# A change to a kernel

A Trainium2 kernel in raw Bass. Each change is traced through the code before it is run; then its result is given, and at the end why.

## The inputs

The reference program's inputs, by name, type and shape:

~~~text
L0_attn_x: float32 [2, 1024, 128]
L0_attn_Wq: float32 [128, 128]
L0_attn_Wk: float32 [128, 128]
L0_attn_Wv: float32 [128, 128]
L0_attn_Wo: float32 [128, 128]
L0_attn_lq1: float32 [4]
L0_attn_lk1: float32 [4]
L0_attn_lq2: float32 [4]
L0_attn_lk2: float32 [4]
L0_attn_rms_w: float32 [8]
L0_ffn_W_r: float32 [128, 128]
L0_ffn_W_k: float32 [128, 128]
L0_ffn_W_v: float32 [128, 128]
L0_ffn_mu_r: float32 [128]
L0_ffn_mu_k: float32 [128]
~~~

## The kernel

This version passes the check below. Parts that the changes do not touch are left out, as marked.

~~~python
import math
from contextlib import ExitStack
import concourse.bass as bass
from concourse import mybir
F32 = mybir.dt.float32
BF16 = mybir.dt.bfloat16
ALU = mybir.AluOpType
ACT = mybir.ActivationFunctionType
AX = mybir.AxisListType
P = 128
BANK = 512
HEADS = 16
D = P // HEADS // 2
VW = 2 * D
SUBS = 4
PAIR = 2
# ... lines 17 to 27 left out
MAX_UNITS = [
# ... lines 29 to 38 left out
NU = len(MAX_UNITS)
MSLOTS = 4
# ... lines 41 to 54 left out
NSEL = sum(map(len, DIAG))
SEL_BY = [sum(map(len, DIAG[: k + 1])) for k in range(NQ)]
BLOCKS_OF = [(0, 3), (1, 2)]
def sum_pieces(k):
    pieces = []
    for c, kb, col, w in QUADS[k]:
        first = 4 - w // P
        for ab, own in enumerate(BLOCKS_OF):
            blocks = [q for q in own if q >= first]
            if blocks:
# ... lines 65 to 76 stand in the diff
SUMS_SLOT = ex_slot(TURN_AT, 1) + 1
MAXIMA_SLOT = ex_slot(MAXIMA_AT, 1) + 1
RING = ex_slot(NQ - 1, 1) + 1
assert RING % EX_BANKS == 0
TILE_AT = {ex_slot(b, i): 2 * b + i for b in range(NQ) for i in range(2)}
def wait(eng, sem, value):
    if isinstance(value, int) and value <= 0:
        return
    eng.wait_ge(sem, value)
def build(nc, x, Wq, Wk, Wv, Wo, lq1, lk1, lq2, lk2, rms_w, W_r, W_k, W_v, mu_r, mu_k, out):
    B, S, _ = x.shape
    NB = S // P
    NT = B * NB
    NCH = NT * P // BANK
    GPB = 2 * HEADS // SUBS
    NG = B * GPB
    NSUB = NG * SUBS
    NPAIR = NSUB // PAIR
# ... lines 95 to 97 left out
    w_bounce = nc.dram_tensor("w_bounce", (HEADS, VW), F32, kind="Internal").ap()
# ... lines 99 to 104 left out
    HEAD = 2 * SUBS * D
# ... lines 106 to 108 left out
    with ExitStack() as ctx:
        def sb(name, shape, dt=F32):
            return ctx.enter_context(nc.sbuf_tensor(name, shape, dt))
# ... lines 112 to 135 left out
        q_chunks = sb("q_chunks", [STRIP - FILL, SUBS], BF16)
        k_chunks = sb("k_chunks", [STRIP - FILL, SUBS], BF16)
        q_fills = sb("q_fills", [STRIP - FILL, NB, SUBS, STRIP], BF16)
        k_fills = sb("k_fills", [STRIP - FILL, NB, SUBS, STRIP], BF16)
        mask_zero = sb("mask_zero", [P, SUBS, P], BF16)
        mask = sb("mask", [P, SUBS, P], BF16)
        pick = sb("pick", [P, SUBS, P], BF16)
        parts = [[sb(f"part_{w}{a}", [P, B, S], BF16) for a in range(3)] for w in "qk"]
        rest = sb("rest", [P, 4, BANK])
        v_all = sb("v_all", [P, NG * NB * 2 * VW])
        v_grp = [sb(f"v_grp{i}", [P, NB, 2, STRIP + VPAD]) for i in range(2)]
        qm = [sb(f"qm{i}", [P, S], BF16) for i in range(2)]
        km = [sb(f"km{i}", [P, S], BF16) for i in range(2)]
        qe = [sb(f"qe{i}", [P, S], BF16) for i in range(2)]
        ke = [sb(f"ke{i}", [P, S], BF16) for i in range(2)]
        max_strips, exp_strips = slice(PAIR * STRIP, P), slice(0, PAIR * STRIP)
        part_max = [sb(f"part_max{i}", [P, PAIR, NB * MSLOTS]) for i in range(2)]
        row_max = sb("row_max", [P, PAIR * NB])
        turn_max = sb("turn_max", [P, P // (PAIR * NB), PAIR * NB], BF16)
        max_rows = sb("max_rows", [2 * PAIR * NB, P], BF16)
# ... lines 156 to 164 stand in the diff
        sq4 = sb("sq4", [P, NB * 2, 4])
        sq2 = sb("sq2", [P, NB * 2, 2])
        sq1 = sb("sq1", [P, NB * 2])
        sq_eps = sb("sq_eps", [P, NB * 2])
        r_rms = sb("r_rms", [P, NB * 2])
        eps_tile = sb("eps_tile", [P, NB * 2])
        attn_n = sb("attn_n", [P, NB * NG * 2 * VW])
        ex = ctx.enter_context(nc.psum_tensor("ex", [P, EX_BANKS, BANK], F32))
        acc = ctx.enter_context(nc.psum_tensor("acc", [P, BANK], F32))
        mx = [ctx.enter_context(nc.psum_tensor(f"mx{i}", [P, 2, BANK], F32)) for i in range(2)]
# ... lines 175 to 179 left out
        pairs = o_scaled[:].rearrange("p (a s x) w -> p a s (x w)", s=2, x=4)
        attn_chunks = attn[:].rearrange("p (h i b c) w -> p c b h i w", h=2, i=2, b=2)
        r_rms_chunks = r_rms[:].rearrange("p (h i b c) -> p c b h i", h=2, i=2, b=2).unsqueeze(5)\
            .broadcast_to([P, 2, 2, 2, 2, VW])
        attn_blocks = attn_n[:].rearrange("p (c q n h w) -> p n c h q w", c=2, q=NB // 2, n=NG, h=2)
        half_pairs = o_scaled[:].rearrange("p (a s b c) w -> p c a s b w", s=2, b=2, c=2)
        attn_halves = attn[:].rearrange("p (a b c) w -> p c a b w", b=2, c=2)
        def attn_out(n, c, ab):
            first, last = BLOCKS_OF[ab]
            return attn_blocks[:, n, c, :, first:last + 1:last - first, :]
        def mx_of(n, pr, m):
            return mx[(m + pr) % 2]
        names = """x_in0 x_in1 wqk_in wv_in w_in small_in bounce_in rms_in
                   ident fills_set fills_in mask_set vpad_set xcol_set
                   xt_done xt_copied_a xt_copied_d proj_done hi_done rest_done mid_done lo_done
                   v_done v_copied_a v_copied_d wt_done mu_ready wt_scaled lam_dots lam_exped lam_done rms_done
                   rows_head rows_b0 rows_b1 qkm_in0 qkm_in1 qke_in0 qke_in1 max_rows_in v_grp_set parts_set
                   max_scored maxed combined max_split max_turned max_copied
# ... lines 198 to 205 stand in the diff
        s_qke = [s["qke_in0"], s["qke_in1"]]
        def pair_of_chunks(t):
            return t[:].rearrange("p b t -> p (b t)").bitcast(F32).rearrange("p (c t) -> p c t", c=2)
        attnT, k_relu, k_act = map(pair_of_chunks, parts[0])
        r_tanh, z0 = map(pair_of_chunks, parts[1][0:2])
        y = xT[:].rearrange("p (t c) -> p t c", t=NT)
        z = y
        res = v_all[:].rearrange("p (t c) -> p t c", t=NT)
        st1 = sb("st1", [P, NT, 6])
        mv1 = sb("mv1", [P, NT, 2])
# ... lines 216 to 219 left out
        st2 = sb("st2", [P, NT, 6])
        mv2 = sb("mv2", [P, NT, 2])
        ve2 = sb("ve2", [P, NT])
        rs2 = sb("rs2", [P, NT])
        nm2 = sb("nm2", [P, NT])
        shift2 = sb("shift2", [P, NT])
        minus_half = sb("minus_half", [P, NB * 2])
        block = ctx.enter_context(nc.Block())
        def load_max_rows(sp, n, pr):
            wait(sp, s["max_scored"], NU * (n - 1))
            sp.dma_start(qm[pr][max_strips, :], q_pair[n]).then_inc(s_qkm[pr], 16)
            sp.dma_start(km[pr][max_strips, :], k_pair[n]).then_inc(s_qkm[pr], 16)
        def load_exp_rows(sp, n, pr):
            wait(sp, s["scored"], 2 * NQ * (n - 1))
            sp.dma_start(qe[pr][exp_strips, :], q_pair[n]).then_inc(s_qke[pr], 16)
            sp.dma_start(ke[pr][exp_strips, :], k_pair[n]).then_inc(s_qke[pr], 16)
        def place_maxima(sp, n, pr, visit):
            wait(sp, s_qke[pr], ROW_LOADS * (visit + 1))
            wait(sp, s["max_copied"], n + 1)
            for e in range(2):
                sp.dma_start(qe[pr][FILL + e:PAIR * STRIP:STRIP, :].rearrange("j (q t) -> j q t", t=P),
                             max_rows[PAIR * NB * e:PAIR * NB * (e + 1), :]).then_inc(s["max_rows_in"], 16)
# ... lines 242 to 251 left out
        def _(sp):
            sp.dma_start(x_tok[:, 0:NB, :], x_tiles[:, 0:NB, :]).then_inc(s["x_in0"], 16)
            sp.dma_start(x_tok[:, NB:NT, :], x_tiles[:, NB:NT, :]).then_inc(s["x_in1"], 16)
# ... lines 255 to 257 left out
            def fill_rows(b, done):
                subs = slice(NSUB // B * b, NSUB // B * (b + 1))
                for target, fill in ((q_rows, q_fill), (k_rows, k_fill)):
                    sp.dma_start(target[subs, FILL:STRIP, :],
                                 fill.unsqueeze(0).broadcast_to([NSUB // B, STRIP - FILL, S])).then_inc(done, 16)
# ... lines 263 to 265 left out
            for i, m in enumerate((mu_r, mu_k)):
                sp.dma_start(mu[:, i:i + 1], m.unsqueeze(1)).then_inc(s["small_in"], 16)
# ... lines 268 to 283 left out
            def pair(n, pr, g):
                if not isinstance(n, int) or n + 3 < NPAIR:
                    load_max_rows(sp, n + 3, 1 - pr)
                if not isinstance(n, int) or n + 1 < NPAIR:
                    place_maxima(sp, n + 1, 1 - pr, g + pr)
                if not isinstance(n, int) or n + 2 < NPAIR:
# ... lines 290 to 305 left out
            sp.dma_start(rms_col[:], w_bounce.rearrange("h w -> (h w)").unsqueeze(1)).then_inc(s["rms_in"], 16)
            sp.wait_ge(s["rows_b1"], 16 * (2 + 2 * len(TERMS)))
            with sp.Fori(1, NG // 2 - 1) as i:
                group(2 * i)
                group(2 * i + 1)
            group(NG - 2)
            group(NG - 1)
            for c in range(NCH):
                sp.wait_ge(s["out_ready"], c + 1)
                if c == NCH - 1:
                    sp.wait_ge(s["rest_ready"], 1)
# ... lines 317 to 319 left out
        def value_place(ch):
            b, kb = ch // 2, ch % 2 * 4
            return v_all[:].rearrange("p (b g k w) -> p b k g w", b=B, g=GPB, k=NB)[:, b, kb:kb + 4]
        v_view = v_all[:].rearrange("p (n k h w) -> p n k h w", n=NG, k=NB, h=2)
        @block.gpsimd
        def _(pool):
# ... lines 326 to 339 left out
            for i, (t, op, fill, base, by_row, by_chunk) in enumerate(fill_steps):
                pool.wait_ge(s["fills_set"], i + 2)
                pool.affine_select(out=t[:], in_=t[:], compare_op=op, fill=fill, base=base,
                                   pattern=[[by_chunk, SUBS]], channel_multiplier=by_row).then_inc(s["fills_set"], 1)
            for i, (t, chunks) in enumerate(((q_fills, q_chunks), (k_fills, k_chunks))):
                for h in range(2):
                    pool.wait_ge(s["fills_set"], 5 + 2 * i + h)
                    pool.tensor_copy(t[:, NB // 2 * h:NB // 2 * (h + 1)],
                                     chunks[:].unsqueeze(1).unsqueeze(3)
                                     .broadcast_to([STRIP - FILL, NB // 2, SUBS, STRIP])).then_inc(s["fills_set"], 1)
            for j in range(SUBS):
                rows = slice(STRIP * j, STRIP * (j + 1))
                pool.wait_ge(s["ident"], 5)
                wait(pool, s["mask_set"], 2 * j)
                pool.affine_select(out=mask[rows], in_=mask_zero[rows], compare_op=ALU.is_ge, fill=NEG, base=0,
                                   pattern=[[STRIP, SUBS], [-1, P]], channel_multiplier=1).then_inc(s["mask_set"], 1)
                pool.wait_ge(s["mask_set"], 2 * j + 1)
                pool.affine_select(out=pick[rows], in_=mask_zero[rows], compare_op=ALU.not_equal, fill=1.0, base=0,
                                   pattern=[[STRIP, SUBS], [-1, P]], channel_multiplier=1).then_inc(s["mask_set"], 1)
            pool.wait_ge(s["mask_set"], 2 * SUBS)
# ... lines 360 to 362 left out
            for i in range(2):
                pool.memset(v_grp[i][:, :, :, VPAD + VW:VPAD + VW + 1], 1.0).then_inc(s["vpad_set"], 1)
            pool.memset(x1T[:, :, 0:1], 0.0).then_inc(s["xcol_set"], 1)
            pool.memset(minus_half[:], -0.5).then_inc(s["half_set"], 1)
            pool.memset(eps_tile[:], VW * RMS_EPS).then_inc(s["half_set"], 1)
            pool.wait_ge(s["half_set"], 2)
            pool.wait_ge(s["vpad_set"], 4)
            def stage_values(n, par):
                if not isinstance(n, int) or n > 1:
                    pool.wait_ge(s["summed"], 2 * NQ * (n - 1)).then_inc(s["values_seen"], 1)
                pool.tensor_copy(v_grp[par][:, :, :, VPAD:VPAD + VW], v_view[:, n]).then_inc(s["v_grp_set"], 1)
            pool.wait_ge(s["v_copied_d"], 2)
            pool.wait_ge(s["v_copied_a"], 2)
            stage_values(0, 0)
# ... lines 377 to 408 stand in the diff
                                           ALU.mult).then_inc(s["attn_ready"], 1)
            def pair(g, par, pr):
                n = 2 * g + pr
                for k in range(NQ):
                    if DIAG[k]:
                        pool.wait_ge(s["exped"], 2 * NQ * n + 2 * k + 2).then_inc(s["quad_seen"], 1)
                    for col in DIAG[k]:
                        e = e_buf[:, k, :, col:col + P]
                        pool.affine_select(out=e, in_=e, compare_op=ALU.is_ge, fill=0.0, base=0,
                                           pattern=[[0, PAIR], [1, P]], channel_multiplier=-1)\
# ... lines 419 to 421 left out
                    if (pr, k) == (1, 2) and not (isinstance(g, int) and g + 1 >= NG):
                        stage_values(g + 1, 1 - par)
                    if isinstance(g, int) and g == NG - 1:
                        for stage, arg in beside.get((pr, k), []):
                            stage(arg)
                    if (pr, k) == (1, NORM_AT_LAST if isinstance(g, int) and g == NG - 1 else 2) \
                            and not (isinstance(g, int) and g == 0):
                        normalise(g - 1, 1 - par)
                        if isinstance(g, int) and g == NG - 1:
                            place_attn(g - 1)
            def group(g, par):
                pair(g, par, 0)
                pair(g, par, 1)
            def root_half(c):
                pool.wait_ge(s["half_steps"], 7 * c + 7)
                pool.tensor_tensor(r_rms[:, c::2], sq_eps[:, c::2], minus_half[:, c::2], ALU.pow)\
                    .then_inc(s["half_rooted"], 1)
            def root(ch, ve, rs, stats, rooted):
                pool.wait_ge(stats, 9 * ch + 9)
                tiles = slice(4 * ch, 4 * ch + 4)
                pool.tensor_tensor(rs[:, tiles], ve[:, tiles], minus_half[:, tiles], ALU.pow).then_inc(rooted, 1)
            def root_and_shift(ch, ve, rs, neg_mean, shift, stats, rooted, shifted):
                root(ch, ve, rs, stats, rooted)
                pool.wait_ge(rooted, ch + 1)
                tiles = slice(4 * ch, 4 * ch + 4)
                pool.tensor_tensor(shift[:, tiles], rs[:, tiles], neg_mean[:, tiles], ALU.mult).then_inc(shifted, 1)
            def root1(ch):
# ... lines 449 to 455 stand in the diff
                group(2 * i, 0)
                group(2 * i + 1, 1)
            group(NG - 2, 0)
            group(NG - 1, 1)
            for stage, arg in ((root_half, 1), (root1, 2), (root1, 3), (root2, 1), (root2, 2), (root2, 3)):
                stage(arg)
        @block.tensor
        def _(pe):
            def max_unit(g, pr, m):
# ... lines 465 to 467 left out
                if m == 0:
                    wait(pe, s_qkm[pr], ROW_LOADS * (g + 1))
                wait(pe, s["maxed"], NU * n + m - 1)
# ... lines 471 to 478 left out
                for c in range(4 if masked else 0):
                    for jj in range(PAIR):
# ... lines 481 to 483 left out
                        cols = mask[rows, c, own].unsqueeze(1).broadcast_to([STRIP, 4, STRIP])
# ... lines 485 to 488 left out
            def place_free(n, at):
                at -= EX_BANKS
                while True:
# ... lines 492 to 495 left out
                    if at in TILE_AT:
                        wait(pe, s["exped"], 2 * NQ * n + TILE_AT[at] + 1)
                        return
                    if at == SUMS_SLOT and not (isinstance(n, int) and n == 0):
                        wait(pe, s["o_stored"], n)
                        return
                    if at == MAXIMA_SLOT and not (isinstance(n, int) and n == NPAIR - 1):
                        wait(pe, s["max_copied"], n + 2)
                        return
                    at -= EX_BANKS
            def turn_maxima(n, bank):
                pe.wait_ge(s["max_split"], n + 1)
                pe.transpose(ex[:, bank, :].bitcast(BF16)[:, 0:P],
                             turn_max[:].rearrange("p e r -> p (e r)"), identb[:]).then_inc(s["max_turned"], 1)
            def score_burst(g, pr, b):
                n = 2 * g + pr
                if b == 0:
                    wait(pe, s_qke[pr], ROW_LOADS * (g + 1))
# ... lines 514 to 525 left out
            def sum_burst(g, par, pr, k):
                n = 2 * g + pr
                alone = isinstance(n, int) and n == NPAIR - 1
                if k == 0:
                    pe.wait_ge(s["v_grp_set"], g + 1)
                    wait(pe, s["acc_copied"], n)
# ... lines 532 to 534 left out
                for c, kb, ab, i, cols in sum_pieces(k):
# ... lines 536 to 539 left out
                    for jj in range(PAIR):
                        strip = slice(STRIP * (2 * jj + ab), STRIP * (2 * jj + ab + 1))
                        v = v_grp[par][:, kb, pr, shift:shift + STRIP]
# ... lines 543 to 550 left out
            def turn_sums(count, pr, turned):
                pe.wait_ge(s["acc_copied"], count)
                for i in range(2):
                    last = pe.transpose(turned[:, P * i:P * (i + 1)], o_rows[pr][:, P * i:P * (i + 1)], identf[:])
# ... lines 555 to 559 left out
            def project_qk(m):
                ch = m // 2
                wait(pe, s["rest_done"], m - 3)
# ... lines 563 to 598 left out
            pe.wait_ge(s["mask_set"], 2 * SUBS)
            pe.wait_ge(s["parts_set"], 3)
            for u in range(NU + EARLY):
                if u == 1:
                    pe.wait_ge(s["v_copied_a"], 2)
                max_unit(0, u // NU, u % NU)
                if u == 4:
                    pe.wait_ge(s["rest_done"], 2 * NCH)
                    turn_weights()
                if u == NU + 3:
                    turn_maxima(0, 2)
            pe.wait_ge(s["wt_scaled"], 1)
            attn_tiles = attn_n[:].rearrange("p (q b e) -> p b q e", q=NB, b=B)
# ... lines 612 to 618 stand in the diff
                    t = 4 * ch + i
                    last = pe.transpose(main[ch][:, P * i:P * (i + 1)], attn_tiles[:, t // NB, t % NB, :],
                                        identf[:])
                last.then_inc(s["a_turned"], 1)
            def project(ch):
                pe.wait_ge(s["rms_done"], 2)
                pe.wait_ge(s["a_copied"], ch + 1)
                for i in range(4):
                    last = pe.matmul(main[ch][:, P * i:P * (i + 1)], attnT[:, ch % 2, P * i:P * (i + 1)],
                                     wo_scaled[:], start=True, stop=True)
# ... lines 629 to 665 left out
            beside = {(0, 1): [(turn_attn, 0)], (0, 2): [(turn_attn, 1)], (0, 3): [(project, 0)],
                      (0, 4): [(project, 1)], (0, 7): [(turn_x1, 0)], (0, 8): [(turn_x1, 1)],
                      (1, 1): [(ffn_k, 0)], (1, 2): [(ffn_r, 0)], (1, 4): [(ffn_o, 0)]}
            def pair(g, par, pr):
                static = isinstance(g, int)
                n = 2 * g + pr
                nxt, prev = (g + pr, 1 - pr), (g - 1 + pr, 1 - pr)
                for b in range(NQ):
                    m = b + EARLY
                    if m < NU and not (static and n + 1 >= NPAIR):
                        max_unit(*nxt, m)
                    if m >= NU and not (static and n + 2 >= NPAIR):
                        max_unit(g + 1, pr, m - NU)
                    score_burst(g, pr, b)
                    if b == MAXIMA_AT and not (static and n + 1 >= NPAIR):
                        place_free(n, MAXIMA_SLOT)
                        turn_maxima(n + 1, MAXIMA_SLOT % EX_BANKS)
                    if b == TURN_AT and not (static and n == 0):
                        place_free(n, SUMS_SLOT)
                        turn_sums(n, 1 - pr, ex[:, SUMS_SLOT % EX_BANKS, 0:HALF])
                    if b == HALF_AT and static and n == NPAIR - 1:
                        turn_sums(NPAIR, pr, acc[:, 0:HALF])
                    if b >= LAG:
                        sum_burst(g, par, pr, b - LAG)
                    elif not (static and n == 0):
                        sum_burst(prev[0], par if pr == 1 else 1 - par, 1 - pr, NQ - LAG + b)
                    if static and g == NG - 1:
                        for stage, ch in beside.get((pr, b), []):
                            stage(ch)
            def group(g, par):
                pair(g, par, 0)
                pair(g, par, 1)
            group(0, 0)
            group(1, 1)
            with pe.Fori(1, NG // 2 - 1) as i:
                group(2 * i, 0)
                group(2 * i + 1, 1)
            group(NG - 2, 0)
            group(NG - 1, 1)
            sum_burst(NG - 1, 1, 1, NQ - 4)
            sum_burst(NG - 1, 1, 1, NQ - 3)
            sum_burst(NG - 1, 1, 1, NQ - 2)
            sum_burst(NG - 1, 1, 1, NQ - 1)
            turn_sums(NPAIR + 1, 0, last_acc)
# ... lines 710 to 725 left out
        def _(act):
# ... lines 727 to 729 left out
            def copy_maxima(n, bank):
                wait(act, s["max_rows_in"], 32 * n)
                act.wait_ge(s["max_turned"], n + 1)
                nc.scalar.copy(max_rows[:], ex[:, bank, :].bitcast(BF16)[0:2 * PAIR * NB, 0:P])\
# ... lines 734 to 771 left out
            for i in range(2):
                src = acc[:, P * i:P * (i + 1)]
                nc.scalar.activation(w_cur[:, i, :], src, ACT.Copy, scale=mu[:, i:i + 1])
                nc.scalar.activation(w_prev[:, i, :], src, ACT.Copy, scale=mu1[:, i:i + 1])
                last = nc.scalar.copy(w_both[:, i, :], src)
            last.then_inc(s["wt_scaled"], 1)
            copy_maxima(0, 2)
            def take_sums(n, pr):
                act.wait_ge(s["summed"], NQ * (n + 1))
                wait(act, s["acc_turned"], n - 1)
# ... lines 782 to 788 stand in the diff
            def take_half(c):
                act.wait_ge(s["summed"], NQ * (NPAIR - 1) + (FIRST_HALF if c == 0 else NQ))
                act.wait_ge(s["acc_turned"], NPAIR - 1)
                nc.scalar.copy(o_rows[1 - c][:], acc[:, 0:HALF] if c == 0 else last_acc)\
# ... lines 793 to 802 stand in the diff
            def copy_x1(ch):
                b, t0 = ch * BANK // S, ch * BANK % S
                act.wait_ge(s["x1_turned"], ch + 1)
                nc.scalar.copy(x1T[:, b, 1 + t0:1 + t0 + BANK], main[ch]).then_inc(s["x1_copied"], 1)
            def relu_k(ch):
                act.wait_ge(s["k_scored"], ch + 1)
                nc.scalar.activation(k_relu[:, ch % 2, :], main[ch], ACT.Relu).then_inc(s["k_relued"], 1)
            def gate_r(ch):
                act.wait_ge(s["r_scored"], ch + 1)
                nc.scalar.activation(r_tanh[:, ch % 2, :], side[ch], ACT.Tanh, scale=0.5).then_inc(s["r_gated"], 1)
# ... lines 813 to 818 left out
                last.then_inc(ready, 1)
            def apply2(ch, count=4):
                apply_norm(z, rs2, shift2, res, ch, s["shifted2"], s["out_ready"], count)
            beside = {(0, 1): [(copy_attn, 0)], (0, 2): [(copy_attn, 1)], (0, 7): [(copy_x1, 0)],
                      (0, 8): [(copy_x1, 1)], (1, 1): [(relu_k, 0)], (1, 2): [(gate_r, 0)]}
            def pair(g, par, pr):
                static = isinstance(g, int)
                n = 2 * g + pr
                for b in range(NQ):
                    if not (static and n == 0):
# ... lines 829 to 837 stand in the diff
                        nc.scalar.activation(e_buf[:, b, i, :], ex[:, ex_slot(b, i) % EX_BANKS, :],
                                             ACT.Exp).then_inc(s["exped"], 1)
                    if b == MAXIMA_AT and not (static and n + 1 >= NPAIR):
                        copy_maxima(n + 1, MAXIMA_SLOT % EX_BANKS)
                    if b == TURN_AT and not (static and n == 0):
                        store_sums(g - 1 + pr, par if pr == 1 else 1 - par, 1 - pr,
                                   ex[:, SUMS_SLOT % EX_BANKS, 0:HALF])
                    if static and g == NG - 1:
                        for stage, ch in beside.get((pr, b), []):
                            stage(ch)
            def group(g, par):
                pair(g, par, 0)
                pair(g, par, 1)
            group(0, 0)
            group(1, 1)
            with act.Fori(1, NG // 2 - 1) as i:
                group(2 * i, 0)
                group(2 * i + 1, 1)
            group(NG - 2, 0)
            group(NG - 1, 1)
            take_half(1)
            store_half(1)
            copy_attn(2)
            relu_k(1)
            gate_r(1)
            copy_attn(3)
            apply2(0)
            copy_x1(2)
# ... lines 866 to 876 stand in the diff
                dve.wait_ge(s["xt_done"], ch + 1)
                nc.vector.tensor_copy(xT[:, BANK * ch:BANK * (ch + 1)], wide[ch]).then_inc(s["xt_copied_d"], 1)
            def remainder(m):
                dve.wait_ge(s["hi_done"], m + 1)
                wait(dve, s["lo_done"], m - 3)
                hi = parts[m % 2][0][:].rearrange("p b t -> p (b t)")[:, BANK * (m // 2):BANK * (m // 2 + 1)]
                nc.vector.scalar_tensor_tensor(out=rest[:, m % 4, :], in0=narrow[m % 4],
                                               scalar=SCALE if m % 2 == 0 else 1.0, in1=hi, op0=ALU.mult,
                                               op1=ALU.subtract).then_inc(s["rest_done"], 1)
            def low(m):
# ... lines 887 to 890 left out
            def lambda_dots():
                dve.wait_ge(s["small_in"], 16 * 6)
                nc.vector.tensor_tensor(lam_prod[:], lam_in[:, 0:2, :], lam_in[:, 2:4, :], ALU.mult)\
                    .then_inc(s["lam_dots"], 1)
                dve.wait_ge(s["lam_dots"], 1)
                nc.vector.tensor_reduce(lam_sum[:], lam_prod[:], AX.X, ALU.add).then_inc(s["lam_dots"], 1)
                nc.vector.tensor_scalar(mu1[:], mu[:], -1.0, 1.0, ALU.mult, ALU.add).then_inc(s["mu_ready"], 1)
            def lambda_pairs():
                dve.wait_ge(s["lam_exped"], 1)
                nc.vector.scalar_tensor_tensor(out=lam_neg[:], in0=lam_exp[:, 1:2], scalar=-LAMBDA_INIT,
                                               in1=lam_exp[:, 0:1], op0=ALU.add, op1=ALU.subtract)\
                    .then_inc(s["lam_done"], 1)
                dve.wait_ge(s["lam_done"], 1)
                lam_view = lam_pair[:].rearrange("p (a s x) -> p s a x", s=2, x=4)
                nc.vector.memset(lam_view[:, 0], 1.0).then_inc(s["lam_paired"], 1)
                nc.vector.tensor_copy(lam_view[:, 1], lam_neg[:].unsqueeze(2).broadcast_to([P, NB * SUBS // 8, 4]))\
                    .then_inc(s["lam_paired"], 1)
            for i in range(2):
                nc.vector.memset(part_max[i][:], NEG).then_inc(s["parts_set"], 1)
            nc.vector.memset(turn_max[:, 2:], 0.0).then_inc(s["parts_set"], 1)
# ... lines 911 to 920 left out
                nc.vector.tensor_copy(value_place(ch), wide[ch].rearrange("p (k g w) -> p k g w", k=4, g=GPB))\
                    .then_inc(s["v_copied_d"], 1)
            def max_unit(g, pr, m):
                n = 2 * g + pr
                _, _, (a, at, step) = MAX_UNITS[m]
                dve.wait_ge(s["max_scored"], NU * n + m + 1)
                if m == 0:
                    wait(dve, s["combined"], 2 * (n - 1))
                target = part_max[pr][:, :, at:at + step * (a - 1) + 1:step]
                nc.vector.tensor_reduce(target, mx_of(n, pr, m)[:].rearrange("p s (a b) -> p s a b", a=a),
# ... lines 931 to 942 stand in the diff
                    .then_inc(s["max_split"], 1)
            remainder(4)
            remainder(5)
            low(4)
            remainder(6)
            low(5)
# ... lines 949 to 955 stand in the diff
                    step(*args)
# ... lines 957 to 967 stand in the diff
                m = b + EARLY
                if m < NU:
                    max_unit(g + pr, 1 - pr, m)
                elif not (static and n + 2 >= NPAIR):
                    max_unit(g + 1, pr, m - NU)
# ... lines 973 to 983 stand in the diff
                        burst(g, par, pr, b)
            group(0, 0)
            group(1, 1)
            with dve.Fori(1, NG // 2 - 1) as i:
# ... lines 988 to 994 stand in the diff
                    nc.vector.bn_stats(st[:, 4 * ch + i, :], src[:, 4 * ch + i, :]).then_inc(stats, 1)
                if between is not None:
                    between()
                dve.wait_ge(stats, 9 * ch + 4)
                for i in range(4):
                    nc.vector.bn_aggr(mv[:, 4 * ch + i, :], st[:, 4 * ch + i, :]).then_inc(stats, 1)
                dve.wait_ge(stats, 9 * ch + 8)
                tiles = slice(4 * ch, 4 * ch + 4)
                if nm is not None:
                    nc.vector.tensor_scalar(nm[:, tiles], mv[:, tiles, 0], -1.0, None, ALU.mult)
                nc.vector.tensor_scalar(ve[:, tiles], mv[:, tiles, 1], LN_EPS, None, ALU.add).then_inc(stats, 1)
            def apply_norm(src, mv, rs, dst, ch, rooted, ready, first=0):
                dve.wait_ge(rooted, ch + 1)
                for i in range(first, 4):
                    t = 4 * ch + i
                    last = nc.vector.tensor_scalar(dst[:, t, :], src[:, t, :], mv[:, t, 0:1], rs[:, t:t + 1],
                                                   ALU.subtract, ALU.mult)
                last.then_inc(ready, 1)
            def apply1(ch):
                apply_norm(y, mv1, rs1, x1, ch, s["rooted1"], s["x1_ready"])
            def apply2(ch, first):
                apply_norm(z, mv2, rs2, res, ch, s["rooted2"], s["rest_ready"], first)
            def norm_attn(ch, between=None):
                dve.wait_ge(s["a_projected"], ch + 1)
                nc.vector.tensor_tensor(y[:, 4 * ch:4 * ch + 4, :], main[ch].rearrange("p (t c) -> p t c", t=4),
                                        x_tok[:, 4 * ch:4 * ch + 4, :], ALU.add).then_inc(s["y_added"], 1)
                dve.wait_ge(s["y_added"], ch + 1)
                norm_stats(y, st1, mv1, ve1, None, ch, s["stats1"], between)
            def mix_x(ch):
# ... lines 1024 to 1026 left out
                wait(dve, s["x_mixed"], 2 * ch)
# ... lines 1028 to 1030 left out
                for i in (1, 0):
                    nc.vector.scalar_tensor_tensor(out=x_mixed[ch][:, i, :], in0=x_step[:], scalar=mu[:, i:i + 1],
                                                   in1=past, op0=ALU.mult, op1=ALU.add).then_inc(s["x_mixed"], 1)
            def square_k(ch):
                dve.wait_ge(s["k_relued"], ch + 1)
                nc.vector.tensor_tensor(k_act[:, ch % 2, :], k_relu[:, ch % 2, :], k_relu[:, ch % 2, :], ALU.mult)\
                    .then_inc(s["k_squared"], 1)
            def gate_ffn(ch):
                dve.wait_ge(s["o_scored"], ch + 1)
                dve.wait_ge(s["r_gated"], ch + 1)
# ... lines 1041 to 1061 stand in the diff
                                        r_lam[:, c::2].unsqueeze(2).broadcast_to([P, NB * SUBS // 2, VW]),
                                        ALU.mult).then_inc(s["half_steps"], 1)
                seen(3)
                nc.vector.tensor_tensor(attn_halves[:, c], half_pairs[:, c, :, 0], half_pairs[:, c, :, 1], ALU.add)\
                    .then_inc(s["half_steps"], 1)
                seen(4)
                nc.vector.tensor_tensor(attn_sq[:, c::2], attn[:, c::2], attn[:, c::2], ALU.mult)\
                    .then_inc(s["half_steps"], 1)
                seen(5)
                nc.vector.tensor_reduce(sq1[:, c::2], attn_sq[:, c::2], AX.X, ALU.add).then_inc(s["half_steps"], 1)
                seen(6)
                nc.vector.tensor_scalar(sq_eps[:, c::2], sq1[:, c::2], VW * RMS_EPS, None, ALU.add)\
                    .then_inc(s["half_steps"], 1)
            def place_half(c):
                dve.wait_ge(s["half_rooted"], c + 1)
                for ab in range(2):
                    nc.vector.tensor_tensor(attn_out(NG - 1, c, ab), attn_chunks[:, c, ab], r_rms_chunks[:, c, ab],
                                            ALU.mult).then_inc(s["attn_ready"], 1)
            dve.wait_ge(s["rms_in"], 16)
            nc.vector.tensor_scalar(rms_scaled[:], rms_col[:], (1.0 - LAMBDA_INIT) * VW ** 0.5, None, ALU.mult)\
                .then_inc(s["rms_done"], 1)
            dve.wait_ge(s["rms_done"], 1)
            dve.wait_ge(s["w_in"], 16 * 4)
            nc.vector.tensor_scalar(wo_scaled[:], wo_sb[:], rms_scaled[:], None, ALU.mult).then_inc(s["rms_done"], 1)
# ... lines 1086 to 1092 stand in the diff
            square_k(0)
            gate_ffn(0)
            norm_ffn(0)
            normalise_half(0)
            place_half(0)
            normalise_half(1)
            norm_attn(2, lambda: place_half(1))
            square_k(1)
            apply1(2)
            norm_attn(3)
            gate_ffn(1)
            apply1(3)
# ... lines 1105 to 1115 stand in the diff
def kernel(**inputs):
    import numpy as _np
    import concourse.bacc as _bacc
    from concourse import mybir as _mybir
    from concourse.bass_utils import run_bass_kernel_spmd as _run
    nc = _bacc.Bacc("TRN2", target_bir_lowering=False, num_devices=1)
    arrays, args = {}, []
    for name in _INS:
        a = _np.ascontiguousarray(inputs[name])
        arrays[f"in_{name}"] = a
# ... lines 1126 to 1131 left out
~~~

## The check

Each version is built for the chip and then run in the instruction-level simulator with its race detector on. The run must end, and the outputs must be finite and agree with the reference within bounds. A version can fail by a data race, a semaphore race, a deadlock, NaN or inf, wrong values, a read of memory that it has not written, or a refusal by the build. The simulator fills memory that was never written with NaN and refuses most reads of bytes that still belong to an earlier tile.

## Change 1, to the kernel above

~~~diff
--- before.py
+++ after.py
@@ -65,12 +65,13 @@
                 cols = [col + P * (q - first) for q in blocks]
                 pieces.append((c, kb, ab, 2 - len(blocks), cols))
     return pieces
-EARLY = 8
+EARLY = 7
 assert EARLY < NU
-TAKE_AT, TURN_AT, MAXIMA_AT, INVERT_AT = 3, 7, 5, 2
+TAKE_AT, TURN_AT, MAXIMA_AT = 3, 7, 5
 LAG = 4
 NORM_AT_LAST = 0
 HALF_AT = LAG + FIRST_HALF
+NORM_STEPS = 13
 EX_BANKS = 3
 def ex_slot(b, i):
     return 2 * b + i + 2 * (b > TURN_AT) + (b > MAXIMA_AT)
@@ -156,9 +157,12 @@
         e_buf = sb("e_buf", [P, NQ, PAIR, BANK])
         o_rows = [sb(f"o_rows{i}", [P, HALF]) for i in range(2)]
         o_tok = [sb(f"o_tok{i}", [P, NB * SUBS, VW + 1]) for i in range(2)]
-        r_den = [sb(f"r_den{i}", [P, NB * SUBS]) for i in range(2)]
+        r_den = sb("r_den", [P, NB * SUBS])
         lam_pair = sb("lam_pair", [P, NB * SUBS])
         r_lam = sb("r_lam", [P, NB * SUBS])
+        den_both = sb("den_both", [P, NB * 2])
+        den_eps = sb("den_eps", [P, NB * 2])
+        eps_den = sb("eps_den", [P, NB * 2])
         o_scaled = sb("o_scaled", [P, NB * SUBS, VW])
         attn = sb("attn", [P, NB * 2, VW])
         attn_sq = sb("attn_sq", [P, NB * 2, VW])
@@ -198,8 +202,8 @@
                    scored exped masked summed acc_copied acc_turned o_stored
                    normed_d attn_ready a_turned a_copied a_projected y_added stats1 x1_ready
                    x1_turned x1_copied x_stepped x_mixed k_scored r_scored k_relued r_gated k_squared o_scored z_scaled z_ready
-                   stats2 rooted1 rooted2 half_set half_steps half_rooted shifted2 quad_seen
-                   den_inverted values_seen norm_seen norm_steps lam_paired out_ready rest_ready
+                   stats2 rooted1 rooted2 half_set half_steps half_rooted half_stored shifted2 quad_seen
+                   values_seen norm_seen norm_steps lam_paired out_ready rest_ready
                    out_stored""".split()
         s = {n: sem(n) for n in names}
         s_qkm = [s["qkm_in0"], s["qkm_in1"]]
@@ -377,32 +381,44 @@
             pool.wait_ge(s["lam_paired"], 2)
             def normalise(n, par):
                 def seen(i):
-                    wait(pool, s["norm_steps"], 9 * n + i)
-                pool.wait_ge(s["den_inverted"], n + 1).then_inc(s["norm_seen"], 1)
-                pool.tensor_tensor(r_lam[:], r_den[par][:], lam_pair[:], ALU.mult).then_inc(s["norm_steps"], 1)
+                    wait(pool, s["norm_steps"], NORM_STEPS * n + i)
+                tok = o_tok[par][:].rearrange("p (a s x) w -> p s a x w", s=2, x=4)
+                scaled = o_scaled[:].rearrange("p (a s x) w -> p s a x w", s=2, x=4)
+                lam = lam_pair[:].rearrange("p (a s x) -> p s a x", s=2, x=4)[:, 1]
+                by_lam = r_lam[:, 0:NB * 2].rearrange("p (a x) -> p a x", x=4)
+                both = den_both[:].rearrange("p (a x) -> p a x", x=4)
+                den = [tok[:, i, :, :, VW] for i in range(2)]
+                wide_den = [d.unsqueeze(3).broadcast_to([P, NB // 2, 4, VW]) for d in (by_lam, den[1])]
+                pool.wait_ge(s["o_stored"], 2 * n + 2).then_inc(s["norm_seen"], 1)
+                pool.tensor_tensor(by_lam, den[0], lam, ALU.mult).then_inc(s["norm_steps"], 1)
+                pool.tensor_tensor(scaled[:, 0], tok[:, 0, :, :, 0:VW], wide_den[1], ALU.mult)\
+                    .then_inc(s["norm_steps"], 1)
+                pool.tensor_tensor(both, den[0], den[1], ALU.mult).then_inc(s["norm_steps"], 1)
                 seen(1)
-                pool.tensor_tensor(o_scaled[:], o_tok[par][:, :, 0:VW],
-                                   r_lam[:].unsqueeze(2).broadcast_to([P, NB * SUBS, VW]),
-                                   ALU.mult).then_inc(s["norm_steps"], 1)
-                seen(2)
+                pool.tensor_tensor(scaled[:, 1], tok[:, 1, :, :, 0:VW], wide_den[0], ALU.mult)\
+                    .then_inc(s["norm_steps"], 1)
+                seen(3)
+                pool.tensor_tensor(den_eps[:], den_both[:], eps_tile[:], ALU.mult).then_inc(s["norm_steps"], 1)
+                seen(5)
+                pool.tensor_tensor(eps_den[:], den_eps[:], den_both[:], ALU.mult).then_inc(s["norm_steps"], 1)
                 pool.tensor_tensor(attn[:].rearrange("p (a x) w -> p a (x w)", x=4), pairs[:, :, 0],
                                    pairs[:, :, 1], ALU.add)\
                     .then_inc(s["norm_steps"], 1)
-                seen(3)
+                seen(7)
                 pool.tensor_tensor(attn_sq[:], attn[:], attn[:], ALU.mult).then_inc(s["norm_steps"], 1)
-                seen(4)
+                seen(8)
                 pool.tensor_tensor(sq4[:], attn_sq[:, :, 0:4], attn_sq[:, :, 4:8], ALU.add)\
                     .then_inc(s["norm_steps"], 1)
-                seen(5)
+                seen(9)
                 pool.tensor_tensor(sq2[:], sq4[:, :, 0:2], sq4[:, :, 2:4], ALU.add).then_inc(s["norm_steps"], 1)
-                seen(6)
+                seen(10)
                 pool.tensor_tensor(sq1[:], sq2[:, :, 0], sq2[:, :, 1], ALU.add).then_inc(s["norm_steps"], 1)
-                seen(7)
-                pool.tensor_tensor(sq_eps[:], sq1[:], eps_tile[:], ALU.add).then_inc(s["norm_steps"], 1)
+                seen(11)
+                pool.tensor_tensor(sq_eps[:], sq1[:], eps_den[:], ALU.add).then_inc(s["norm_steps"], 1)
             def place_attn(n):
-                wait(pool, s["norm_steps"], 9 * n + 8)
+                wait(pool, s["norm_steps"], NORM_STEPS * n + 12)
                 pool.tensor_tensor(r_rms[:], sq_eps[:], minus_half[:], ALU.pow).then_inc(s["norm_steps"], 1)
-                pool.wait_ge(s["norm_steps"], 9 * n + 9).then_inc(s["norm_seen"], 1)
+                pool.wait_ge(s["norm_steps"], NORM_STEPS * (n + 1)).then_inc(s["norm_seen"], 1)
                 for c in range(2):
                     for ab in range(2):
                         pool.tensor_tensor(attn_out(n, c, ab), attn_chunks[:, c, ab], r_rms_chunks[:, c, ab],
@@ -449,7 +465,7 @@
                 root(ch, ve1, rs1, s["stats1"], s["rooted1"])
             def root2(ch):
                 root_and_shift(ch, ve2, rs2, nm2, shift2, s["stats2"], s["rooted2"], s["shifted2"])
-            beside = {(0, 2): [(root1, 0)], (0, 7): [(root1, 1)], (1, 7): [(root2, 0)], (1, 8): [(root_half, 0)]}
+            beside = {(0, 2): [(root1, 0)], (0, 3): [(root1, 1)], (1, 3): [(root2, 0)], (1, 8): [(root_half, 0)]}
             group(0, 0)
             group(1, 1)
             with pool.Fori(1, NG // 2 - 1) as i:
@@ -612,7 +628,7 @@
             def turn_attn(ch):
                 pe.wait_ge(s["attn_ready"], (4 * GPB, 4 * GPB, 4 * NG - 2, 4 * NG)[ch])
                 if ch == 0:
-                    pe.wait_ge(s["maxed"], NU * NPAIR)
+                    pe.wait_ge(s["maxed"], NU * NPAIR - 1)
                 if ch == 3:
                     pe.wait_ge(s["z_scaled"], 1)
                 for i in range(4):
@@ -782,7 +798,7 @@
                 nc.scalar.copy(o_rows[pr][:], acc[:, 0:HALF]).then_inc(s["acc_copied"], 1)
             def store_sums(g, par, pr, turned):
                 act.wait_ge(s["acc_turned"], 2 * g + pr + 1)
-                wait(act, s["norm_steps"], 9 * (g - 1))
+                wait(act, s["norm_steps"], NORM_STEPS * (g - 1))
                 nc.scalar.copy(o_tok[par][:, 16 * pr:16 * (pr + 1), :],
                                turned.rearrange("p (a w) -> p a w", w=VPAD)[:, :, 0:VW + 1])\
                     .then_inc(s["o_stored"], 1)
@@ -793,10 +809,10 @@
                     .then_inc(s["acc_copied"], 1)
             def store_half(c):
                 act.wait_ge(s["acc_turned"], NPAIR + c)
-                act.wait_ge(s["norm_steps"], 9 * (NG - 2))
+                act.wait_ge(s["norm_steps"], NORM_STEPS * (NG - 2))
                 turned = (acc[:, 0:HALF] if c == 0 else last_acc).rearrange("p (a c w) -> p c a w", c=2, w=VPAD)
                 nc.scalar.copy(o_tok[1][:, 16:32].rearrange("p (a c) w -> p c a w", c=2)[:, c],
-                               turned[:, c, :, 0:VW + 1]).then_inc(s["o_stored"], 1)
+                               turned[:, c, :, 0:VW + 1]).then_inc(s["half_stored"], 1)
             def copy_attn(ch):
                 act.wait_ge(s["a_turned"], ch + 1)
                 nc.scalar.copy(attnT[:, ch % 2, :], main[ch]).then_inc(s["a_copied"], 1)
@@ -829,9 +845,9 @@
                         act.wait_ge(s["summed"], NQ * (n - 1) + b + 1)
                     if b == HALF_AT and static and n == NPAIR - 1:
                         take_half(0)
-                    if b == HALF_AT + 1 and static and n == NPAIR - 1:
-                        store_half(0)
                     for i in range(PAIR):
+                        if (b, i) == (HALF_AT, 1) and static and n == NPAIR - 1:
+                            store_half(0)
                         if (b, i) == (TAKE_AT, 1) and not (static and n == 0):
                             take_sums(n - 1, 1 - pr)
                         act.wait_ge(s["scored"], 2 * NQ * n + 2 * b + i + 1)
@@ -866,11 +882,11 @@
             relu_k(2)
             gate_r(2)
             copy_x1(3)
-            apply2(1)
             relu_k(3)
             gate_r(3)
+            apply2(1)
             apply2(2)
-            apply2(3, 2)
+            apply2(3, 1)
         @block.vector
         def _(dve):
             def copy_x(ch):
@@ -931,12 +947,10 @@
                                         AX.X, ALU.max).then_inc(s["maxed"], 1)
             def combine(n, par):
                 dve.wait_ge(s["maxed"], NU * (n + 1))
-                nc.vector.tensor_reduce(row_max[:], part_max[par][:].rearrange("p j (q i) -> p (j q) i", i=MSLOTS),
-                                        AX.X, ALU.max).then_inc(s["combined"], 1)
-            def split_high(n):
-                dve.wait_ge(s["combined"], 2 * n + 1)
+                blocks = part_max[par][:].rearrange("p j (q i) -> p (j q) i", i=MSLOTS)
+                nc.vector.tensor_reduce(row_max[:], blocks, AX.X, ALU.max).then_inc(s["combined"], 1)
                 wait(dve, s["max_turned"], n)
-                nc.vector.tensor_copy(turn_max[:, 0], row_max[:]).then_inc(s["combined"], 1)
+                nc.vector.tensor_reduce(turn_max[:, 0], blocks, AX.X, ALU.max).then_inc(s["combined"], 1)
             def split_low(n):
                 dve.wait_ge(s["combined"], 2 * n + 2)
                 nc.vector.tensor_tensor(turn_max[:, 1], row_max[:], turn_max[:, 0], ALU.subtract)\
@@ -949,7 +963,7 @@
             remainder(7)
             dve.wait_ge(s["parts_set"], 3)
             late = {0: [(low, 6)], 1: [(low, 7)],
-                    NU: [(combine, 0, 0)], NU + 1: [(split_high, 0)], NU + 2: [(split_low, 0)]}
+                    NU: [(combine, 0, 0)], NU + 1: [(split_low, 0)]}
             for u in range(NU + EARLY):
                 max_unit(0, u // NU, u % NU)
                 for step, *args in late.get(u, []):
@@ -957,11 +971,6 @@
                 if u == 4:
                     lambda_dots()
             lambda_pairs()
-            def invert(n, par):
-                dve.wait_ge(s["o_stored"], 2 * n + 2)
-                wait(dve, s["norm_steps"], 9 * (n - 1))
-                nc.vector.reciprocal(r_den[par][:], o_tok[par][:, :, VW])\
-                    .then_inc(s["den_inverted"], 1)
             def burst(g, par, pr, b):
                 static = isinstance(g, int)
                 n = 2 * g + pr
@@ -973,11 +982,7 @@
                 if m == NU:
                     combine(n + 1, 1 - pr)
                 if m == NU + 1:
-                    split_high(n + 1)
-                if m == NU + 2:
                     split_low(n + 1)
-                if (pr, b) == (1, INVERT_AT) and not (static and g == 0):
-                    invert(g - 1, 1 - par)
             def group(g, par):
                 for pr in range(PAIR):
                     for b in range(NQ):
@@ -988,7 +993,7 @@
                 group(2 * i, 0)
                 group(2 * i + 1, 1)
             group(NG - 2, 0)
-            for b in range(NU - EARLY + 3):
+            for b in range(NU - EARLY + 2):
                 burst(NG - 1, 1, 0, b)
             def norm_stats(src, st, mv, ve, nm, ch, stats, between=None):
                 for i in range(4):
@@ -1041,21 +1046,22 @@
                 nc.vector.scalar_tensor_tensor(out=z0[:, ch % 2, :], in0=r_tanh[:, ch % 2, :], scalar=1.0,
                                                in1=main[ch], op0=ALU.add, op1=ALU.mult)\
                     .then_inc(s["z_scaled"], 1)
-            def norm_ffn(ch):
+            def norm_ffn(ch, between=None):
                 dve.wait_ge(s["z_scaled"], ch + 1)
                 nc.vector.tensor_tensor(z[:, 4 * ch:4 * ch + 4, :], z0[:, ch % 2, :].rearrange("p (t c) -> p t c", t=4),
                                         x1[:, 4 * ch:4 * ch + 4, :], ALU.add).then_inc(s["z_ready"], 1)
                 dve.wait_ge(s["z_ready"], ch + 1)
-                norm_stats(z, st2, mv2, ve2, nm2, ch, s["stats2"])
+                norm_stats(z, st2, mv2, ve2, nm2, ch, s["stats2"], between)
             def normalise_half(c):
                 def seen(i):
                     dve.wait_ge(s["half_steps"], 7 * c + i)
-                dve.wait_ge(s["o_stored"], NPAIR + c)
+                dve.wait_ge(s["o_stored"], NPAIR - 1)
+                dve.wait_ge(s["half_stored"], c + 1)
                 if c == 0:
                     dve.wait_ge(s["attn_ready"], 4 * (NG - 1))
-                nc.vector.reciprocal(r_den[1][:, c::2], o_tok[1][:, c::2, VW]).then_inc(s["half_steps"], 1)
+                nc.vector.reciprocal(r_den[:, c::2], o_tok[1][:, c::2, VW]).then_inc(s["half_steps"], 1)
                 seen(1)
-                nc.vector.tensor_tensor(r_lam[:, c::2], r_den[1][:, c::2], lam_pair[:, c::2], ALU.mult)\
+                nc.vector.tensor_tensor(r_lam[:, c::2], r_den[:, c::2], lam_pair[:, c::2], ALU.mult)\
                     .then_inc(s["half_steps"], 1)
                 seen(2)
                 nc.vector.tensor_tensor(o_scaled[:, c::2], o_tok[1][:, c::2, 0:VW],
@@ -1086,7 +1092,6 @@
             norm_attn(0)
             norm_attn(1)
             apply1(0)
-            invert(NG - 2, 0)
             apply1(1)
             mix_x(0)
             mix_x(1)
@@ -1105,11 +1110,10 @@
             square_k(2)
             norm_ffn(1)
             gate_ffn(2)
-            norm_ffn(2)
-            square_k(3)
+            norm_ffn(2, lambda: square_k(3))
             gate_ffn(3)
             norm_ffn(3)
-            apply2(3, 2)
+            apply2(3, 1)
 _INS = ["L0_attn_x", "L0_attn_Wq", "L0_attn_Wk", "L0_attn_Wv", "L0_attn_Wo", "L0_attn_lq1", "L0_attn_lk1",
         "L0_attn_lq2", "L0_attn_lk2", "L0_attn_rms_w", "L0_ffn_W_r", "L0_ffn_W_k", "L0_ffn_W_v",
         "L0_ffn_mu_r", "L0_ffn_mu_k"]
~~~

### Trace

1. The hunks, in order.
 - EARLY 8→7; INVERT_AT dropped; NORM_STEPS=13 added.
 - `r_den` becomes one tile; `den_both`, `den_eps`, `eps_den` are new, [P,16] F32 each. SBUF grows by 3*64-128 = 64 bytes per partition.
 - Semaphore `half_stored` replaces `den_inverted`.
 - Pool `normalise` and `place_attn` are rewritten, 13 steps instead of 9.
 - Pool `beside`: root1(1) moves to (0,3), root2(0) to (1,3).
 - PE `turn_attn(0)` waits `maxed` for one less.
 - ACT `store_sums` and `store_half` use the new constants; `store_half` increments `half_stored` and moves to (HALF_AT, i=1); `apply2(1)` moves; `apply2(3, 1)`.
 - DVE `combine` writes `turn_max[:, 0]` itself; `split_high` and `invert` are gone; the last burst loop is one shorter per NU-EARLY; `square_k(3)` goes inside `norm_ffn(2)`; `apply2(3, 1)`.

2. Does EARLY=7 keep the unit counts? PE and DVE take m = b+EARLY for b in 0..NQ-1, and the units past NU must number EARLY, so NQ = NU. The ring assert gives ex_slot(8,1)+1 = 16+1+2+1+1 = 21 with NQ=9, a multiple of 3. For b=0,1 the units are m=7,8 of n+1; b=2..8 give units 0..6 of n+2. DVE does `combine` at b=2 and `split_low` at b=3; the last loop is range(9-7+2)=4, so b=3 is included. PE turns maxima at b=5. In the prologue u runs to 15, combine is at 9, split_low at 10, `turn_maxima` at u=12. The counts agree.

3. Is `combine` ordered? The first reduce raises `combined` to 2n+1, then `wait(dve, s["max_turned"], n)` protects `turn_max` from PE's previous transpose, and the second reduce reaches 2n+2. `split_low` waits 2n+2, which covers both. `max_unit` with m=0 waits `combined` 2*(n-1), which is pair n-2 with both reads of that `part_max` finished. At b=2 the unit 0 of n+2 waits 2n+2, set in the previous pair, so it cannot wait on the combine behind it. The bf16 output is the same rounding as the removed copy. A max selects and does not sum; the Trainium skill does not say whether a builder check objects to a bf16 output here. This stays a small residue.

4. Is the new arithmetic right? `o_tok` holds N1,d1,N2,d2 in the (a s x) order. Now X = N1*d2 + N2*(d1*lam), which is d1*d2 times the former value. `eps_den` = VW*eps*(d1*d2)^2, so X/sqrt(sum X^2 + eps_den) equals the old quotient. Denominators are sums of exp after a max subtraction, at most about 1024 terms, so squares stay far inside fp32. Views: [P,4,4,8] against a denominator broadcast with w stride 0; this is three free dimensions, as `attn_out` has.

5. Do the `seen` values cover each read? Steps: 1 by_lam, 2 scaled0, 3 both, seen(1), 4 scaled1, seen(3), 5 den_eps, seen(5), 6 eps_den, 7 attn (needs 2 and 4), seen(7), 8 attn_sq, seen(8), 9 sq4, seen(9), 10 sq2, seen(10), 11 sq1, seen(11), 12 sq_eps (needs 6 and 11), then 12 and 13 in `place_attn`. For n=14: base 182, last 195 = 13*15. `eps_tile` is covered by half_set 2 and `lam_pair` by lam_paired 2. No gap.

6. Is `o_tok` protected? Pool waits o_stored 2n+2; for n=14 that is 30, stored at pair 30, b=7, and Pool needs it at (1,0) of pair 31. Reuse by ACT waits 13*(g-1), the end of normalise(g-2). `store_half` waits 13*14, the end of group 13, which used o_tok[1]. DVE's `r_lam` and `sq_eps` writes in `normalise_half` follow attn_ready 60, after Pool's last placement. Closed.

7. Can the moved `store_half(0)` hang? take_half(0) waits acc_turned NPAIR-1, made at PE b=7, while b=7's slot needs the b=6 exps, so HALF_AT is at least 7; the old HALF_AT+1 had to be below 9, so it is 7. PE at b=7: score_burst; place_free(17) waits for slot 14, tile (6,1); turn_sums(NPAIR-1); turn_sums(NPAIR) waits for take_half(0). ACT then does exp(7,0) and store_half(0) with acc_turned NPAIR, which depends on no later exp. store_sums now comes after store_half, which explains the separate semaphore: PE's slot 20 waits o_stored n, and half stores no longer count there. DVE waits NPAIR-1 and half_stored c+1, both reached. A hidden wait on o_stored NPAIR cannot be read off.

8. Can the earlier Pool roots hang? root1(1) at (0,3) waits stats1 18, from norm_attn(1), from project(1) at PE (0,4). Before that PE needs sum_burst(0), masked at Pool k=0, and ACT take_sums at b=3. Neither needs Pool beyond k=3. root2(0) at (1,3) waits stats2 9, from ffn_o(0) at PE (1,4); that needs sum_burst(0) of the pair, already masked, relu_k(0) and gate_r(0) at ACT b=1,2, and DVE up to norm_ffn(0), which stands ahead of normalise_half. apply1(1) needs rooted1 2, given at (0,3). No cycle.

9. Does `maxed` NU*NPAIR-1 free the banks? Outstanding is unit 8 of the last pair, pr=1, in mx[(8+1)%2] = mx[1]. So main[0] must lie in mx[0], and so must main[1], because turn_attn(1) at b=2 has no `maxed` wait. The lines defining `main` are left out. The wait `z_scaled` 1 before main[3] fits main[3] sharing a bank with main[0], with main[0] and main[1] in mx[0], but it does not prove it.

10. The tail. square_k(3) inside norm_ffn(2) waits k_relued 4; ACT reaches relu_k(3) after copy_x1(3), now without apply2(1) in front. gate_ffn(2) is already past. k_act[1] was consumed by ffn_o(1) before gate_ffn(1). ACT covers tile 0 of the last chunk and DVE 1..3: all four are written. The out_ready order 0,1,2,3 holds. The PE tail is left out, yet nothing printed ties ffn_k(3) to stats2 of chunk 2.

11. No printed line yields a fault. The riskiest access is turn_attn(0) and turn_attn(1) beside DVE's read of mx[1], closed by the `maxed` wait if `main[0:2]` lie in mx[0]; after that comes the bf16 reduce output. The forecast is a pass, with a PSUM race as the main alternative.

Verdict before the run: it passes the check (chance of passing: 77 in 100).

### Result

The version passed the check. It also gave the right result on a Trainium2 chip.

## Why change 1 passed

A near version failed with a data race:

~~~text
PsumBankConflict: PSUM bank conflict (core 0): PE WRITE(ex) and the earlier Activation READ(ex) both use PSUM bank 2, partitions 0-31, and nothing orders them: the earlier instruction is Activation instruction #710 and engine PE is only synchronized with Activation instructions through #709.
Prior Instruction I-4595 : ACT TensorCopy wait:S[norm_steps]>=182 out=[dt.float32@o_tok1_set:[[288, 128], [1, 144]]] in=[dt.float32@ex_set+1024:[[1536, 128], [16, 16], [1, 9]]]  update:S[o_stored]++1
[cut]
~~~

From that version to this one:

~~~diff
--- before.py
+++ after.py
@@ -203,5 +203,5 @@
                    normed_d attn_ready a_turned a_copied a_projected y_added stats1 x1_ready
                    x1_turned x1_copied x_stepped x_mixed k_scored r_scored k_relued r_gated k_squared o_scored z_scaled z_ready
-                   stats2 rooted1 rooted2 half_set half_steps half_rooted shifted2 quad_seen
+                   stats2 rooted1 rooted2 half_set half_steps half_rooted half_stored shifted2 quad_seen
                    values_seen norm_seen norm_steps lam_paired out_ready rest_ready
                    out_stored""".split()
@@ -813,5 +813,5 @@
                 turned = (acc[:, 0:HALF] if c == 0 else last_acc).rearrange("p (a c w) -> p c a w", c=2, w=VPAD)
                 nc.scalar.copy(o_tok[1][:, 16:32].rearrange("p (a c) w -> p c a w", c=2)[:, c],
-                               turned[:, c, :, 0:VW + 1]).then_inc(s["o_stored"], 1)
+                               turned[:, c, :, 0:VW + 1]).then_inc(s["half_stored"], 1)
             def copy_attn(ch):
                 act.wait_ge(s["a_turned"], ch + 1)
@@ -1056,5 +1056,6 @@
                 def seen(i):
                     dve.wait_ge(s["half_steps"], 7 * c + i)
-                dve.wait_ge(s["o_stored"], NPAIR + c)
+                dve.wait_ge(s["o_stored"], NPAIR - 1)
+                dve.wait_ge(s["half_stored"], c + 1)
                 if c == 0:
                     dve.wait_ge(s["attn_ready"], 4 * (NG - 1))
~~~

The place most easily broken is ACT's order in the last pair, n = 31. `SUMS_SLOT` is `ex_slot(7, 1) + 1` = 17, in bank 17 % 3 = 2. PE's tile (8, 1) has slot 20, also bank 2, so `place_free` steps back to 17 and runs `wait(pe, s["o_stored"], n)`, a wait for 31. Before b = 7, ACT has stored pairs 0 to 29, a count of 30.

The change moves `store_half(0)` between the two exps of b = 7, ahead of `store_sums`. If it raised `o_stored`, it would supply the 31st increment while `store_sums` had not yet read bank 2. The near version did that. Its message names exactly that read: `norm_steps>=182` is 13 * 14, the output is `o_tok1`, and the input is `ex` at element 1024, bank 2. PE was ordered only through Activation #709, likely the exp of tile (7, 1), whose bank PE needs for slot 19; the read is #710.

Here `store_half` raises `half_stored`, so only `store_sums` can make `o_stored` 31. DVE waits for `NPAIR - 1` and `half_stored` c + 1. Before the change, `store_half(0)` ran at `HALF_AT + 1` = 8, after `store_sums`, so one shared count was safe. The rule comes from code and message: a count proves a read finished only if every increment that can complete it is the read's own or comes after the read.

The trace in hindsight. The forecast was right. Step 7 decided it: it placed `store_half` before `store_sums`, tied slot 20 to `o_stored` and gave that as the reason for the separate semaphore. Step 1 is false in "the last burst loop is one shorter": with NU = 9 it is 9 - 8 + 3 = 4 trips before and 9 - 7 + 2 = 4 after. The other counts hold: RING 21, `norm_steps` 182 and 195, last unit in `mx[1]`. Step 9 rested on the left-out `main` lines, step 10 on the left-out PE tail, and step 7 left a hidden `o_stored` wait open. The pass, in simulator and on chip, shows no fault from these, nor a build refusal of the bf16 maximum in step 3.

To carry over. When a store is moved ahead of another that increments the same semaphore, recount every wait on it in the new order, and check that the increment which meets each wait is the one for the bank being reused.
